# A change to a kernel

A Trainium2 kernel in Tile for eight cores. Each change is traced through the code before it is run; then its result is given, and at the end why.

## The inputs

From the reference program:

~~~python
kernel_name = 'mk_adj_preln_d1_adj_512_d36d89'
def setup_float32(seed: int = 0):
    np.random.seed(seed)
    _w = jnp.asarray
    def _rec_inputs():
        import jax
        import jax.numpy as jnp
        _gk = jax.random.key(0)
        x = -0.0002928 + 1 * jax.random.normal(jax.random.fold_in(_gk, 1), (16, 1024, 512), jnp.float32)
        _w = (1.0 + jnp.arange(1024, dtype=jnp.float32)) ** -0.5
        _w = _w / _w.mean()
        _pij = jnp.clip(0.00390625 * _w[:, None] * _w[None, :], 0.0, 1.0)
        _a = jax.random.uniform(jax.random.fold_in(_gk, 2), (1024, 1024)) < _pij
        _a = jnp.logical_or(_a, jnp.eye(1024, dtype=bool))
        _af = _a.astype(jnp.float32)
        adj = _af
        return x, adj
    x, adj = _rec_inputs()
    def _L0_gnn_setup():
        import jax, jax.numpy as jnp
        import numpy as np
        B, N, D = (4, 2048, 512)
        H, HD = (8, 64)
        key = jax.random.key(0)
        ks = jax.random.split(key, 6)
        x = jax.random.normal(ks[0], (B, N, D), dtype=jnp.float32)
        adj = (jax.random.uniform(ks[1], (N, N)) < 0.1).astype(jnp.float32)
        adj = jnp.maximum(adj, jnp.eye(N, dtype=jnp.float32))
        s = 0.02
        Wq = jax.random.normal(ks[2], (D, H * HD), dtype=jnp.float32) * s
        Wk = jax.random.normal(ks[3], (D, H * HD), dtype=jnp.float32) * s
        Wv = jax.random.normal(ks[4], (D, H * HD), dtype=jnp.float32) * s
        bq = jnp.zeros((H * HD,), dtype=jnp.float32)
        bk = jnp.zeros((H * HD,), dtype=jnp.float32)
        bv = jnp.zeros((H * HD,), dtype=jnp.float32)
        return {'x': x, 'adj': adj, 'Wq': Wq, 'bq': bq, 'Wk': Wk, 'bk': bk, 'Wv': Wv, 'bv': bv}
    _L0_gnn_all = _L0_gnn_setup()
    _L0_gnn_in = {k: v for k, v in _L0_gnn_all.items() if k in ('Wq', 'bq', 'Wk', 'bk', 'Wv', 'bv', )}
    del _L0_gnn_all
    return {
        "x": x,
        "adj": adj,
        "L0_gnn_Wq": _L0_gnn_in["Wq"],
        "L0_gnn_bq": _L0_gnn_in["bq"],
        "L0_gnn_Wk": _L0_gnn_in["Wk"],
        "L0_gnn_bk": _L0_gnn_in["bk"],
        "L0_gnn_Wv": _L0_gnn_in["Wv"],
        "L0_gnn_bv": _L0_gnn_in["bv"],
    }
def setup_inputs():
    return {k: jnp.asarray(v).astype(jnp.bfloat16) for k, v in setup_float32(0).items()}
~~~

## The kernel

This version passes the check below.

~~~python
import random
from contextlib import ExitStack
import concourse.bass as bass
from concourse import mybir
from concourse.kernels.custom_comms.mesh import tile_mesh_allgather_device
from concourse.libnrt import PhysicalAddress, get_dma_mask_from_physical, logical_to_physical_core_id
BF = mybir.dt.bfloat16
F32 = mybir.dt.float32
ALU = mybir.AluOpType
ACT = mybir.ActivationFunctionType
ENG = mybir.EngineType
GROUPS = [list(range(8))]
TR_HI = 0.96
Z_LO, Z_HI = 2.0 ** -40, 2.0 ** 40
B, N, D, H, HD = 2, 1024, 512, 8, 64
RUN = 3
NE = 30
ACT_STATS = ((0, 0),)
LAT = 0.2
MM = 0.263
PLAN = {"rate": 1.404, "stall": 0.235, "av0": 16.857, "av1": 0.718, "av2": 16.038, "av3": 11.91, "klead": 4.137, "vlead": 22.914, "solo": 15, "bunch": 0.0, "seed": 12567, "jit": 1.585, "hm": 4, "cut": 5, "gate": 30.0, "neq": -0.3, "ln1": 27.257, "lns": 2, "chk": 44.032, "tm": 0, "moves": []}
SW = 0.108
TAILS = [
    ((0, 256), (256, 512), (512, 640), (640, 768), (768, 896), (896, 1024)),
    ((0, 1024),),
    ((0, 512), (512, 1024)),
    ((0, 256), (256, 1024)),
    ((0, 768), (768, 1024)),
    ((0, 512), (512, 768), (768, 1024)),
]
CUTS = [
    ((0, 256), (256, 256), (512, 256), (768, 128), (896, 128)),
    ((0, 512), (512, 256), (768, 128), (896, 128)),
    ((0, 512), (512, 256), (768, 256)),
    ((0, 256), (256, 256), (512, 256), (768, 256)),
    ((0, 512), (512, 128), (640, 128), (768, 128), (896, 128)),
    ((0, 256), (256, 256), (512, 128), (640, 128), (768, 128), (896, 128)),
]
def input_shard_spec():
    return {"x": (("core_a", "core_b", "hbm"), None, None)}
class Task:
    def __init__(self, name, eng, deps, emit, prio, need=False, free=None, kind="F", unit=None, lag=0.0):
        self.name, self.eng, self.deps, self.emit, self.prio = name, eng, list(deps), emit, prio
        self.need, self.free, self.kind, self.unit = need, free, kind, unit
        self.lag = lag
        self.slot_of = self.end = self.at = None
    def ready(self, eng):
        t = 0.0
        for d in self.deps:
            if d.end is None:
                return None
            t = max(t, d.end + (self.lag if d.at == eng else LAT))
        return t
class Planner:
    def __init__(self):
        self.tasks = []
        self.order = []
    def add(self, *a, **k):
        t = Task(*a, **k)
        self.tasks.append(t)
        return t
    def run(self, t0):
        free_at = {"PE": t0, "ACT": t0, "DVE": t0, "POOL": t0}
        slots = {s: t0 for s in ("s0", "s1", "s2", "f0", "f1")}
        busy = set()
        mode = "F"
        pending = {e: [] for e in free_at}
        for t in self.tasks:
            for e in t.eng:
                pending[e].append(t)
        S = sorted((t for t in pending["PE"] if t.kind == "S"), key=lambda t: t.unit)
        pending["PE"] = [t for t in pending["PE"] if t.kind != "S"]
        si = 0
        left = len(self.tasks)
        rng = random.Random(PLAN["seed"])
        for t in self.tasks:
            t.prio += PLAN["jit"] * (rng.random() - 0.5)
        stalls, bunches = [PLAN["stall"]] * 16, [PLAN["bunch"]] * 16
        for move in PLAN["moves"]:
            rng = random.Random(move)
            share, size = (0.01, 0.03, 0.08, 0.2)[move % 4], (2.0, 6.0)[move // 4 % 2]
            for t in self.tasks:
                if rng.random() < share:
                    t.prio += rng.gauss(0.0, size)
            if move // 8 % 2:
                part = rng.choice((stalls, bunches))
                k = rng.randrange(16)
                part[k] = max(0.0, part[k] + rng.gauss(0.0, 0.3))
        late_at = 1e9
        for t in sorted(pending["PE"], key=lambda t: -t.prio):
            late_at = min(t.prio, late_at) - t.eng["PE"] / PLAN["rate"]
            t.latest = late_at
        def done(t, e, start):
            t.at, t.end = e, start + t.eng[e]
            free_at[e] = t.end
            self.order.append((start, len(self.order), t))
            for f in t.free or ():
                busy.discard(f.slot_of)
                slots[f.slot_of] = t.end + LAT
        while left:
            best = None
            for e in ("ACT", "DVE", "POOL"):
                now = free_at[e]
                cand = None
                for t in pending[e]:
                    r = t.ready(e)
                    if r is None:
                        continue
                    st = max(now, r)
                    late = st > now + 0.02
                    key = (late, st if late else t.prio, t.prio)
                    if e == "POOL" and t.kind == "mask" and not late:
                        key = (False, 1000 - t.prio, 0)
                    if cand is None or key < cand[0]:
                        cand = (key, st, t)
                if cand is not None and (best is None or cand[1] < best[0]):
                    best = (cand[1], e, cand[2])
            now = free_at["PE"]
            stall_max, bunch = stalls[min(si * 16 // len(S), 15)], bunches[min(si * 16 // len(S), 15)]
            fs = sorted((slots[s], s) for s in slots if s not in busy and s[0] == "s")
            ff = sorted((slots[s], s) for s in slots if s not in busy and (s[0] == "f" or not 0 < si < len(S)))
            srun = None
            want = min(RUN, len(S) - si)
            if want:
                st = now + (SW if mode == "F" else 0.0)
                use = []
                for k in range(min(want, len(fs))):
                    r = S[si + k].ready("PE")
                    if r is None:
                        break
                    nst = max(st, r - k * MM, fs[k][0] - k * MM)
                    if k and nst > st + bunch:
                        break
                    st = nst
                    use.append(fs[k][1])
                if use:
                    srun = (st, use)
            fc = None
            for t in pending["PE"]:
                r = t.ready("PE")
                if r is None:
                    continue
                sl = None
                if t.need is True:
                    if not ff:
                        continue
                    r = max(r, ff[0][0])
                    sl = ff[0][1]
                st = max(now + (SW if mode == "S" else 0.0), r)
                late = st > now + 0.3
                key = (late, st if late else t.prio, t.prio)
                if fc is None or key < fc[0]:
                    fc = (key, st, t, sl)
            pick = None
            if srun and fc:
                stall, fst = srun[0] - now, fc[1] - now
                if fc[2].latest <= si and fst <= max(stall, stall_max):
                    pick = "F"
                elif len(srun[1]) == want and stall <= max(stall_max, fst):
                    pick = "S"
                elif len(srun[1]) == want or fst < stall + MM * len(srun[1]):
                    pick = "F"
                else:
                    pick = "S"
            elif srun or fc:
                pick = "S" if srun else "F"
            if pick == "S" and (best is None or srun[0] <= best[0]):
                for k, s in enumerate(srun[1]):
                    S[si].slot_of = s
                    busy.add(s)
                    done(S[si], "PE", srun[0] + k * MM)
                    si += 1
                    left -= 1
                mode = "S"
                continue
            if pick == "F" and (best is None or fc[1] <= best[0]):
                _, st, t, sl = fc
                if t.need is True:
                    t.slot_of = sl
                    busy.add(sl)
                elif t.need:
                    t.slot_of = t.need.slot_of
                pending["PE"].remove(t)
                done(t, "PE", st)
                mode = "F"
                left -= 1
                continue
            assert best is not None, [t.name for t in self.tasks if t.end is None][:20]
            st, e, t = best
            for q in t.eng:
                pending[q].remove(t)
            done(t, e, st)
            left -= 1
        self.order.sort(key=lambda z: z[:2])
        sends = [(s, t.unit) for s, _, t in self.order if t.name.startswith("snd")]
        dma = trig = 0.0
        n_early = len([i for i in range(len(sends)) if sum(z for _, z in sends[i:]) > 1.5])
        for i, (s, z) in enumerate(sends):
            if i >= n_early:
                trig = max(s + 2.3 + 2 * z, trig + 0.8)
                dma = max(dma + 0.7 * z, trig + 1.0) + 5.1 * z
                continue
            trig = max(s + 2.1 + 4.4 * z, trig + 0.8)
            go = max(dma + 0.7 * z, trig + 1.2)
            dur = 5.56 * z
            for s2, z2 in sends[i + 1:n_early]:
                lo, hi = s2 + 1.9, s2 + 2.1 + 4.4 * z2
                dur += 2.78 * z2 * max(0.0, min(hi, go + dur + 2.78 * z2) - max(lo, go)) / (hi - lo)
            dma = go + dur
        return dma + 2.15
def kernel(tc, ins, outs):
    nc = tc.nc
    out = outs[0]
    x, adj = ins["x"], ins["adj"]
    engs = {"DVE": nc.vector, "POOL": nc.gpsimd}
    with ExitStack() as st:
        const = st.enter_context(tc.tile_pool(name="const", bufs=1))
        xp = st.enter_context(tc.tile_pool(name="xp", bufs=1))
        hp = st.enter_context(tc.tile_pool(name="hp", bufs=6))
        small = st.enter_context(tc.tile_pool(name="small", bufs=8))
        big = st.enter_context(tc.tile_pool(name="big", bufs=1))
        ep = st.enter_context(tc.tile_pool(name="ep", bufs=NE))
        op = st.enter_context(tc.tile_pool(name="op", bufs=4))
        fp = st.enter_context(tc.tile_pool(name="fp", bufs=1))
        ring = st.enter_context(tc.tile_pool(name="ring", bufs=1, space=bass.MemoryType.PSUM))
        def slot(task, name, dt=F32):
            n = (1024 if task.slot_of[0] == "s" else 512) * (1 if dt == F32 else 2)
            return ring.tile([128, n], dt, name=name, tag=task.slot_of)
        nc.scalar.preload_act_table_set("natural_log_exp_and_others")
        ident = const.tile([128, 128], BF, name="ident")
        nc.gpsimd.memset(ident[:], 0.0)
        nc.gpsimd.affine_select(
            out=ident[:], in_=ident[:], compare_op=ALU.not_equal, fill=1.0, base=0,
            pattern=[[-1, 128]], channel_multiplier=1)
        xall = [xp.tile([128, 8, D], BF, name=f"x{b}") for b in range(B)]
        xt = [[xall[b][:, 4 * h:4 * h + 4, :] for h in range(2)] for b in range(B)]
        def load_x(b, h, pieces):
            src = x[b, h * 512:(h + 1) * 512, :].rearrange("(t p) d -> p t d", p=128)
            n = 4 // pieces
            for i in range(pieces):
                nc.sync.dma_start(out=xt[b][h][:, i * n:(i + 1) * n, :], in_=src[:, i * n:(i + 1) * n, :])
        w = {}
        wkq = const.tile([128, 2, 4, 384], BF, name="wkq")
        for i, nm in enumerate(("q", "k")):
            w[nm, 0] = const.tile([128, 4, 128], BF, name=f"w{nm}0")
            w[nm, 1] = wkq[:, i, :, :]
        w["v"] = const.tile([128, 4, D], BF, name="wv")
        mt = big.tile([128, 8, N], BF, name="mt")
        def wsrc(nm):
            return ins[f"L0_gnn_W{nm}"][:, :].rearrange("(k p) c -> p k c", p=128)
        def load_adj(j):
            nc.sync.dma_start_transpose(mt[:, j, :], adj[:, j * 128:(j + 1) * 128])
        bq = const.tile([128, 4], BF, name="bq")
        bk = const.tile([128, 4], BF, name="bk")
        bv = const.tile([128, D], BF, name="bv")
        load_x(0, 0, 4)
        nc.sync.dma_start(out=w["k", 0][:], in_=wsrc("k")[:, :, 0:128])
        nc.sync.dma_start(out=w["q", 0][:], in_=wsrc("q")[:, :, 0:128])
        load_x(0, 1, 4)
        load_adj(0)
        load_adj(1)
        nc.sync.dma_start(out=w["v"][:], in_=wsrc("v"))
        for j in range(2, 8):
            load_adj(j)
        nc.sync.dma_start(out=w["k", 1], in_=wsrc("k")[:, :, 128:512])
        nc.sync.dma_start(out=w["q", 1], in_=wsrc("q")[:, :, 128:512])
        load_x(1, 0, 1)
        load_x(1, 1, 1)
        wg = fp.tile([128, 4, 256], BF, name="of4")[:, 0:2, :].rearrange("p a c -> p (a c)").rearrange("p (k i c) -> p k i c", k=4, i=2)
        bg = const.tile([128, 2, HD], BF, name="bg")
        nc.gpsimd.memset(bg[:], 0.0)
        arow = fp.tile([128, 4, 256], BF, name="of5")[:].rearrange("p a c -> p (a c)")
        pid = nc.sync.partition_id()
        nc.sync.dma_start(out=arow, in_=adj[bass.ds(pid * 128, 128), :])
        for i, nm in enumerate("qk"):
            nc.sync.dma_start(out=wg[:, :, i, :], in_=wsrc(nm)[:, :, bass.ds(pid * HD, HD)])
            nc.sync.dma_start(out=bg[0:1, i, :], in_=ins[f"L0_gnn_b{nm}"][bass.ds(pid * HD, HD)].unsqueeze(0))
        with nc.allow_non_contiguous_dma(reason="bias columns"):
            nc.gpsimd.dma_start(out=bq[:], in_=ins["L0_gnn_bq"][:].rearrange("(k p) -> p k", p=128))
            nc.gpsimd.dma_start(out=bk[:], in_=ins["L0_gnn_bk"][:].rearrange("(k p) -> p k", p=128))
        nc.gpsimd.dma_start(out=bv[:], in_=ins["L0_gnn_bv"][:].unsqueeze(0).broadcast_to([128, D]))
        zero = const.tile([128, 512], BF, name="zero")
        nc.vector.memset(zero[:], 0.0)
        eps = const.tile([128, 1], F32, name="eps")
        nc.vector.memset(eps[:], 1e-5)
        hT = [big.tile([128, 4, N], BF, name=f"hT{b}") for b in range(B)]
        qall = [[big.tile([128, N], BF, name=f"qT{b}{p}") for p in range(4)] for b in range(B)]
        qT = [[[qall[b][p][:, 512 * h:512 * h + 512] for h in range(2)] for p in range(4)] for b in range(B)]
        kall = [[big.tile([128, N], BF, name=f"kT{b}{p}") for p in range(4)] for b in range(B)]
        kT = [[[kall[b][p][:, 512 * h:512 * h + 512] for h in range(2)] for p in range(4)] for b in range(B)]
        v = [[big.tile([128, 8, 2, HD + 1], BF, name=f"v{b}{p}") for p in range(4)] for b in range(B)]
        for b in range(B):
            for p in range(4):
                nc.gpsimd.memset(v[b][p][:, :, :, HD:HD + 1], 1.0)
        order = []
        for b in range(B):
            for pp in range(2):
                if (b, pp) == (1, 1):
                    cut = CUTS[PLAN["cut"]]
                    for lo, hi in TAILS[PLAN["tm"]]:
                        order += [(b, 2 * pp + q, r0, n) for q in range(2) for r0, n in cut if lo <= r0 < hi]
                elif PLAN["hm"] >> (2 * b + pp) & 1:
                    order += [(b, 2 * pp + q, 512 * h, 512) for h in range(2) for q in range(2)]
                else:
                    order += [(b, 2 * pp + q, 512 * h, 512) for q in range(2) for h in range(2)]
        units = []
        first = []
        for g, (b, p, r0, n) in enumerate(order):
            first.append(len(units))
            k = 512 // n
            units += [(g, j, k) for j in range(0, 8, k)]
        NU = len(units)
        rz = big.tile([128, len(order), 2, 4], F32, name="rz")
        if any(n < 512 for *_, n in order):
            nc.gpsimd.memset(rz[:], 1.0)
        pieces = []
        for b, p, r0, n in order:
            if p % 2 == 1:
                pieces.append((b, p // 2, r0, n))
        late = [k for k in pieces if k[:2] == (1, 1)]
        early = [k for k in pieces if k not in late]
        held = [k for i, k in enumerate(pieces) if sum(q[3] for q in pieces[i:]) <= 768]
        lands = {k: nc.dram_tensor(f"land{i}", [8, k[3], 256], BF) for i, k in enumerate(pieces) if k not in held}
        fts = {}
        cc = None
        cst = st.enter_context(ExitStack())
        ok = big.tile([128, 2], BF, name="ok")
        oks = big.tile([128, 8, 2], BF, name="oks")
        ones = const.tile([128, 128], BF, name="ones")
        nc.vector.memset(ones[:], 1.0)
        bm = const.tile([128, 128], BF, name="bm")
        nc.gpsimd.memset(bm[:], 0.0)
        nc.gpsimd.memset(bm[0:64, 0:64], 1.0)
        nc.gpsimd.memset(bm[64:128, 64:128], 1.0)
        gs = [big.tile([128, 128], BF if i < 2 else F32, name=f"gs{i}") for i in range(3)]
        tr = const.tile([128, 2], BF, name="tr")
        trs = const.tile([128, 1], F32, name="trs")
        tr2 = const.tile([128, 2], F32, name="tr2")
        okr = const.tile([128, 1], F32, name="okr")
        low = const.tile([1, 1], F32, name="low")
        flag = const.tile([1, 1], mybir.dt.int32, name="flag")
        def open_collective():
            nonlocal cc
            cc = cst.enter_context(tc.collective(
                replica_groups=GROUPS, shared_outs=[*(lands[k][:] for k in early), oks[:]],
                sems=len(early) + 1))
        def reopen_collective():
            nonlocal cc
            cst.close()
            room = [big.tile([128, 4, N], BF, name=f"hT{b}")[:].rearrange("p a c -> p (a c)") for b in range(B)]
            room.append(const.tile([128, 4, D], BF, name="wv")[:].rearrange("p a c -> p (a c)"))
            room.append(const.tile([128, 2, 4, 384], BF, name="wkq")[:].rearrange("p i a c -> p (i a c)"))
            cells = [room[i // 2][:, i % 2 * 2048:(i % 2 + 1) * 2048] for i in range(4)]
            cells += [room[2][:, 0:2048], room[3][:, 0:2048]]
            i = 0
            for k in held:
                if k[3] == 256:
                    lands[k] = room[i // 2].rearrange("p (r t c) -> p r t c", r=8, t=2)
                else:
                    lands[k] = cells[i].rearrange("p (r t c) -> p r t c", r=8, t=1)
                i += k[3] // 128
            cc = cst.enter_context(tc.collective(replica_groups=GROUPS, shared_outs=[*room, *(lands[k][:] for k in late if k not in held)], sems=len(late)))
        def out_at(r, b, pp, r0, n):
            return out[2 * r + b, r0:r0 + n, pp * 256:(pp + 1) * 256]
        def send(key):
            land = lands[key]
            src = fts.pop(key)
            b, pp, r0, n = key
            group = early if key in early else late
            sem = cc.sems[group.index(key)]
            whole = land if key in held else land[:]
            for arm in tc.SwitchCoreId([ENG.Pool, ENG.SP], n=128):
                rank = arm.logical % 8
                root = logical_to_physical_core_id(arm.logical - rank, arm.node_id_4, trn_type="TRN2")
                if rank:
                    pa = PhysicalAddress.from_phys(root, node_id=arm.node_id_4)
                    dst = (land[:, rank, :, :] if key in held
                           else land[rank].rearrange("(t p) d -> p t d", p=128))
                    cc.remote_dma(
                        dst, src[:], remote_sem=sem, pid=pa.pnc, routing_id=pa.rid,
                        dma_engine_mask=get_dma_mask_from_physical(arm.pa.phys, root))
                else:
                    if key == group[0]:
                        cc.wait_entry_barrier(synchronizes=[whole])
                    total = 0
                    for r in range(1, 8):
                        c = logical_to_physical_core_id(arm.logical + r, arm.node_id_4, trn_type="TRN2")
                        total += bin(get_dma_mask_from_physical(c, root)).count("1")
                    nc.sync.dma_start(out=out_at(0, *key).rearrange("(t p) d -> p t d", p=128), in_=src[:])
                    cc.wait_inc(sem, total, acquire=[whole])
                    rest = out[:, :, :].rearrange("(r b) n c -> b n r c", b=2)[
                        b, r0:r0 + n, 1:8, pp * 256:(pp + 1) * 256]
                    if key not in held:
                        nc.sync.dma_start(out=rest, in_=land[1:8].rearrange("r n c -> n r c"))
                    else:
                        for t in range(n // 128):
                            nc.sync.dma_start(out=rest[t * 128:(t + 1) * 128], in_=land[:, 1:8, t, :])
        P = Planner()
        arrive = {}
        opened = Task("gate", {}, [], None, 0)
        opened.end, opened.at = 30.0, "DMA"
        opened = P.add("open", {"POOL": 0.3}, [opened], open_collective, -100)
        tcur = 1.9
        for key, us in ((("x", 0, 0), .4), (("x", 0, 1), .4), (("x", 0, 2), .4), (("x", 0, 3), .4),
                        (("wk", 0), .7), (("wq", 0), .7), (("x", 0, 4), .4), (("x", 0, 5), .4), (("x", 0, 6), .4), (("x", 0, 7), .4),
                        (("adj", 0), 1.2), (("adj", 1), 1.2), (("wv",), 1.45), (("adj", 2), 1.2), (("adj", 3), 1.2),
                        (("adj", 4), 1.2), (("adj", 5), 1.2), (("adj", 6), 1.2), (("adj", 7), 1.2),
                        (("wk", 1), 1.1), (("wq", 1), 1.1), (("x", 1, 3), 1.6), (("x", 1, 7), 1.6), (("chk",), 6.0)):
            tcur += us
            t = Task("dma", {}, [], None, 0)
            t.end, t.at = tcur, "DMA"
            arrive[key] = t
        for i in range(3):
            arrive["x", 1, i], arrive["x", 1, 4 + i] = arrive["x", 1, 3], arrive["x", 1, 7]
        Tpe, norm, Tev, QKev, Vev, neq = {}, {}, {}, {}, {}, {}
        hns = {}
        PEproj, Vpe = [], []
        def ln_task(b, g, dl, after=()):
            d = {"mv": None}
            deps = []
            def mv():
                if d["mv"] is None:
                    d["mv"] = small.tile([128, 2, 2], F32, name="mv")
                return d["mv"]
            def stats(t):
                def f():
                    xs = xt[b][t // 4][:, t % 4, :]
                    d[t] = small.tile([128, 6], F32, name="stats")
                    nc.vector.bn_stats(d[t][:], xs)
                return f
            def stats_act(t):
                def f():
                    xs = xt[b][t // 4][:, t % 4, :]
                    m = mv()[:, t % 2, :]
                    sm = small.tile([128, 2], F32, name="sm")
                    hns[b, g] = hp.tile([128, 2, D], BF, name="hn")
                    junk = hns[b, g][:, t % 2, :]
                    nc.scalar.activation(junk, xs, ACT.Identity, accum_out=sm[:, 0:1])
                    nc.scalar.activation(m[:, 0:1], sm[:, 0:1], ACT.Identity, scale=1.0 / D)
                    nc.scalar.activation(sm[:, 1:2], sm[:, 0:1], ACT.Identity, scale=-(D ** -1.5))
                    nc.scalar.activation(junk, xs, ACT.Square, scale=D ** -0.5, bias=sm[:, 1:2], accum_out=m[:, 1:2])
                return f
            def neg():
                for t in (2 * g, 2 * g + 1):
                    if t in d:
                        nc.vector.bn_aggr(mv()[:, t % 2, :], d[t][:])
                d["nm"] = small.tile([128, 2], F32, name="nm")
                nc.vector.tensor_scalar(d["nm"][:], mv()[:, :, 0], -1.0, None, op0=ALU.mult)
            def rs():
                d["rs"] = small.tile([128, 2], F32, name="rstd")
                nc.scalar.activation(d["rs"][:], mv()[:, :, 1], ACT.Ln, bias=eps[:])
                nc.scalar.activation(d["rs"][:], d["rs"][:], ACT.Exp, scale=-0.5)
            def nrm(t):
                def f():
                    if (b, g) not in hns:
                        hns[b, g] = hp.tile([128, 2, D], BF, name="hn")
                    engs[norm[b, t].at].tensor_scalar(
                        hns[b, g][:, t % 2, :], xt[b][t // 4][:, t % 4, :], d["nm"][:, t % 2:t % 2 + 1],
                        d["rs"][:, t % 2:t % 2 + 1], op0=ALU.add, op1=ALU.mult)
                return f
            for t in (2 * g, 2 * g + 1):
                if (b, t) in ACT_STATS:
                    deps.append(P.add(f"st{b}{t}", {"ACT": 1.7}, [arrive["x", b, t]], stats_act(t), dl - 1500))
                else:
                    deps.append(P.add(f"st{b}{t}", {"DVE": 0.605}, [arrive["x", b, t], *after], stats(t), dl + t % 2))
            k = P.add(f"nm{b}{g}", {"DVE": 0.3}, deps, neg, dl - 0.5, lag=0.13)
            c = P.add(f"rs{b}{g}", {"ACT": 0.44}, [k], rs, dl - 1000)
            for t in (2 * g, 2 * g + 1):
                norm[b, t] = P.add(f"n{b}{t}", {"DVE": 0.33} if (b, t) == (0, 3) else {"DVE": 0.33, "POOL": 0.75}, [c], nrm(t), dl - 1)
        def T_tasks(b, g, dl):
            d = {}
            def pe():
                d["tv"] = slot(d["pe"], "tp", BF)[:][:, 0:1024].rearrange("p (k c) -> p k c", k=4)
                for k in range(4):
                    for u in range(2):
                        nc.tensor.transpose(d["tv"][:, k, u * 128:(u + 1) * 128],
                                            hns[b, g][:, u, k * 128:(k + 1) * 128], ident[:])
            def evac():
                dst = hT[b][:, :, g * 256:(g + 1) * 256]
                if d["ev"].at == "ACT":
                    nc.scalar.activation(dst, d["tv"], ACT.Relu)
                else:
                    nc.vector.tensor_scalar(dst, d["tv"], 0.0, None, op0=ALU.max)
            d["pe"] = P.add(f"T{b}{g}", {"PE": 0.55}, [norm[b, 2 * g], norm[b, 2 * g + 1]], pe, dl, need=True)
            d["ev"] = P.add(f"Te{b}{g}", {"DVE": 0.62, "ACT": 0.92} if b == 0 else {"DVE": 0.62},
                            [d["pe"]], evac, dl - 600, free=[d["pe"]])
            Tev[b, g] = d["ev"]
            Tpe[b, g] = d["pe"]
        def QK_task(b, p, nm, h, dl):
            d = {}
            dst, bias = {"q": (qT, bq), "k": (kT, bk)}[nm]
            def pe():
                d["ps"] = slot(d["pe"], "qk")
                wt = w[nm, 0][:] if p == 0 else w[nm, 1][:, :, (p - 1) * 128:p * 128]
                for k in range(4):
                    nc.tensor.matmul(d["ps"][:, 0:512], wt[:, k, :],
                                     hT[b][:, k, h * 512:(h + 1) * 512], start=(k == 0), stop=(k == 3))
            def evac():
                if d["ev"].at == "ACT":
                    nc.scalar.activation(dst[b][p][h], d["ps"][:, 0:512], ACT.Identity, bias=bias[:, p:p + 1])
                else:
                    nc.vector.tensor_scalar(dst[b][p][h], d["ps"][:, 0:512], bias[:, p:p + 1], None, op0=ALU.add)
            deps = [Tev[b, 2 * h], Tev[b, 2 * h + 1], arrive["w" + nm, min(p, 1)]]
            d["pe"] = P.add(f"QK{b}{p}{nm}{h}", {"PE": 4 * MM}, deps, pe, dl, need=True)
            d["ev"] = P.add(f"QKe{b}{p}{nm}{h}", {"DVE": 0.66, "ACT": 0.58} if (b, p) == (0, 0) else {"DVE": 0.66}, [d["pe"]], evac, dl - 500, free=[d["pe"]])
            QKev[b, p, nm, h] = d["ev"]
            PEproj.append(d["pe"])
        def V_task(b, p, jh, dl):
            d = {}
            def pe():
                d["ps"] = slot(d["pe"], "vps")
                for i in range(4):
                    j = 4 * jh + i
                    for k in range(4):
                        nc.tensor.matmul(d["ps"][:, i * 128:(i + 1) * 128], hT[b][:, k, j * 128:(j + 1) * 128],
                                         w["v"][:, k, p * 128:(p + 1) * 128], start=(k == 0), stop=(k == 3))
            def evac():
                bb = bv[:, p * 128:(p + 1) * 128].rearrange("p (i d) -> p i d", i=2)
                nc.vector.tensor_tensor(
                    v[b][p][:, 4 * jh:4 * jh + 4, :, 0:HD],
                    d["ps"][:, 0:512].rearrange("p (j i d) -> p j i d", j=4, i=2),
                    bb.unsqueeze(1).broadcast_to([128, 4, 2, HD]), op=ALU.add)
            d["pe"] = P.add(f"V{b}{p}{jh}", {"PE": 1.06}, [Tev[b, 2 * jh], Tev[b, 2 * jh + 1], arrive["wv",]],
                            pe, dl, need=True)
            d["ev"] = P.add(f"Ve{b}{p}{jh}", {"DVE": 0.66}, [d["pe"]], evac, dl - 400, free=[d["pe"]])
            Vev[b, p, jh] = d["ev"]
            PEproj.append(d["pe"])
            if b == 0:
                Vpe.append(d["pe"])
        def neq_task(j, dl):
            def f():
                nc.vector.tensor_scalar(mt[:, j, :], mt[:, j, :], 0.0, None, op0=ALU.not_equal)
            neq[j] = P.add(f"neq{j}", {"DVE": 0.36}, [arrive["adj", j]], f, dl)
        es, maskt, fins = {}, {}, {}
        AVu = {}
        sends, reopened = [], []
        def S_tasks(u):
            g, j, nj = units[u]
            b, p, r0, n = order[g]
            h = r0 // 512
            d = {}
            def pe():
                d["s"] = slot(d["pe"], "s")
                for a in range(nj):
                    jj = j + a
                    for i in range(2):
                        r = slice(64 * i, 64 * i + 64)
                        nc.tensor.matmul(
                            d["s"][:, i * 512 + a * n:i * 512 + (a + 1) * n],
                            kT[b][p][jj // 4][r, (jj % 4) * 128:(jj % 4 + 1) * 128],
                            qT[b][p][h][r, r0 - 512 * h:r0 - 512 * h + n], start=True, stop=True)
            def ex():
                es[u] = ep.tile([128, 2, nj, n], BF, name="e")
                nc.scalar.activation(es[u][:].rearrange("p a j c -> p (a j c)"), d["s"][:], ACT.Exp, scale=0.125)
            def mk():
                engs[maskt[u].at].tensor_tensor(
                    es[u][:], es[u][:],
                    mt[:, j:j + nj, r0:r0 + n].unsqueeze(1).broadcast_to([128, 2, nj, n]), op=ALU.mult)
            deps = [QKev[b, p, "k", (j + nj - 1) // 4], QKev[b, p, "q", h]]
            if u >= NE:
                deps.append(AVu[u - NE])
            d["pe"] = P.add(f"S{u}", {"PE": MM}, deps, pe, u, kind="S", unit=u)
            if u == RUN - 1:
                for t in Vpe:
                    t.deps.append(d["pe"])
            e = P.add(f"E{u}", {"ACT": 0.904}, [d["pe"]], ex, u - 1000, free=[d["pe"]])
            maskt[u] = P.add(f"M{u}", {"DVE": 0.602} if u >= NU - PLAN["solo"] else {"DVE": 0.602, "POOL": 2.073},
                             [e] + [neq[j + a] for a in range(nj)], mk, u + 8, kind="mask")
        def AV_tasks(g):
            b, p, r0, n = order[g]
            nt, k = n // 128, 512 // n
            u0 = first[g]
            nu = 8 // k
            evs, lasts = [], []
            d = {}
            key = (b, p // 2, r0, n)
            def of_tile():
                if key not in fts:
                    fts[key] = fp.tile([128, nt, 256], BF, name=f"of{pieces.index(key)}")
                return fts[key]
            tail = g >= len(order) - 2
            split = g == len(order) - 1
            for i in range(2):
                cuts = [(0, nu)] if not split else [(0, nu - 1), (nu - 1, 1)]
                prev = None
                for c0, cn in cuts:
                    def pe(i=i, c0=c0, cn=cn):
                        if c0 == 0:
                            d["ps", i] = slot(d["pe", i], "av")
                        av = d["ps", i][:, 0:65 * nt].rearrange("p (t c) -> p t c", t=nt)
                        d["av", i] = av
                        for u in range(u0 + c0, u0 + c0 + cn):
                            em = es[u]
                            for a in range(k):
                                j = units[u][1] + a
                                for t in range(nt):
                                    nc.tensor.matmul(
                                        av[:, t, :], em[:, i, a, t * 128:(t + 1) * 128], v[b][p][:, j, i, :],
                                        start=(j == 0 and t == 0), stop=(j == 7), skip_group_check=True)
                    deps = [maskt[u] for u in range(u0 + c0, u0 + c0 + cn)]
                    deps += [Vev[b, p, jh] for jh in range(2)]
                    if prev is not None:
                        deps.append(prev)
                    elif i:
                        deps.append(d["pe", 0])
                    prev = P.add(f"AV{g}.{i}.{c0}", {"PE": cn * 0.132}, deps, pe, u0 + NE - PLAN[f"av{2 * b + p // 2}"],
                                 need=True if c0 == 0 else d["pe", i])
                    if c0 == 0:
                        d["pe", i] = prev
                    if i:
                        for u in range(u0 + c0, u0 + c0 + cn):
                            AVu[u] = prev
                def evac(i=i):
                    if "ot" not in d:
                        d["ot"] = op.tile([128, nt, 2, HD], BF, name="ot")
                    r = rz[:, g, i, 0:nt]
                    nc.vector.reciprocal(r, d["av", i][:, :, HD])
                    nc.vector.tensor_tensor(d["ot"][:, :, i, :], d["av", i][:, :, 0:HD],
                                            r.unsqueeze(2).broadcast_to([128, nt, HD]), op=ALU.mult)
                if nt > 1:
                    evs.append(P.add(f"AVe{g}.{i}", {"DVE": 0.27 + 0.07 * nt}, [prev], evac,
                                     u0 - 450, free=[d["pe", i]]))
                else:
                    lasts.append(prev)
            def evac_add():
                for i in range(2):
                    nc.vector.reciprocal(rz[:, g, i, 0:1], d["av", i][:, 0, HD:HD + 1])
                for i in range(2):
                    c = p * 128 + i * HD
                    nc.vector.scalar_tensor_tensor(
                        of_tile()[:, 0, c % 256:c % 256 + HD], d["av", i][:, 0, 0:HD], rz[:, g, i, 0:1],
                        xt[b][r0 // 512][:, r0 // 128 % 4, c:c + HD], op0=ALU.mult, op1=ALU.add)
            if nt == 1:
                evs.append(P.add(f"AVe{g}", {"DVE": 0.55}, lasts, evac_add,
                                 u0 + (60 if g == len(order) - 2 else -450), free=[d["pe", 0], d["pe", 1]]))
            def fin():
                q = p % 2
                engs[d["fin"].at].tensor_tensor(
                    of_tile()[:, :, q * 128:(q + 1) * 128], d["ot"][:].rearrange("p t i d -> p t (i d)"),
                    xt[b][r0 // 512][:, r0 // 128 % 4:r0 // 128 % 4 + nt, p * 128:(p + 1) * 128], op=ALU.add)
            if nt == 1:
                fins[g] = evs
            else:
                d["fin"] = P.add(f"fin{g}", {"DVE": 0.1 + 0.065 * nt} if tail else {"POOL": 0.15 + 0.25 * nt}, evs, fin, u0 - 100)
                fins[g] = [d["fin"]]
            if p % 2 == 1:
                key2 = [k for k in range(g) if (order[k][0], order[k][1] // 2, *order[k][2:]) == key][0]
                deps = [*fins[g], *fins[key2], opened]
                if key in late:
                    if key == late[0]:
                        reopened.append(P.add("reopen", {"POOL": 0.4}, [*sends, *PEproj], reopen_collective, u0 - 200))
                    deps += reopened
                sends.append(P.add(f"snd{g}", {"POOL": 0.3}, deps, lambda: send(key), u0 - 100, unit=n / 512))
        for g in range(4):
            ln_task(0, g, (-600, -590, -180, -170)[g], after=[Tpe[0, 1]] if g > 1 else ())
            T_tasks(0, g, (-60, -58, 0.5, 0.6)[g])
        QK_task(0, 0, "k", 0, -30)
        QK_task(0, 0, "q", 0, -29)
        QK_task(0, 0, "k", 1, 0.7)
        QK_task(0, 0, "q", 1, 3)
        for j in range(8):
            neq_task(j, PLAN["neq"] + j)
        for g in range(4):
            ln_task(1, g, PLAN["ln1"] + PLAN["lns"] * g)
        for g in range(4):
            T_tasks(1, g, PLAN["ln1"] + 6 + (PLAN["lns"] - 1) * g)
        for b in range(B):
            for p in range(4):
                u0 = first[min(g for g, o in enumerate(order) if o[:2] == (b, p))]
                if (b, p) != (0, 0):
                    for nm, h, o in (("k", 0, 6), ("q", 0, 5), ("k", 1, 2), ("q", 1, -2)):
                        QK_task(b, p, nm, h, u0 - o + 6 - PLAN["klead"])
                for jh in range(2):
                    V_task(b, p, jh, u0 + NE - PLAN["vlead"] + jh)
        for g in range(len(order)):
            for u in range(first[g], first[g] + 8 * order[g][3] // 512):
                S_tasks(u)
            AV_tasks(g)
        def warm(n):
            def f():
                ps = ring.tile([128, 512], F32, name="warm", tag="s2")
                for _ in range(n):
                    nc.tensor.matmul(ps[:], ident[:], zero[:], start=True, stop=True)
            return f
        warm(13)()
        for g in range(3):
            P.add(f"warm{g}", {"PE": 0.27}, [Tpe[0, g]], warm(2 if g == 0 else 1), (-59.5, -57.5, 0.55)[g])
        def gram(step):
            def pe():
                d = grams[step]
                d["ps"] = slot(d["pe"], "gram")
                o = d["ps"][:, 0:128]
                if step == 0:
                    for k in range(4):
                        m = wg[:, k, :, :].rearrange("p i c -> p (i c)")
                        nc.tensor.matmul(o, m, m, start=(k == 0), stop=False)
                    m = bg[:].rearrange("p i c -> p (i c)")
                    nc.tensor.matmul(o, m, m, start=False, stop=True)
                else:
                    nc.tensor.matmul(o, gs[step - 1][:], gs[step - 1][:], start=True, stop=True)
            return pe
        def gram_evac(step):
            def f():
                ps = grams[step]["ps"][:, 0:128]
                if step == 0:
                    nc.vector.tensor_tensor(gs[0][:], ps, bm[:], op=ALU.mult)
                    return
                nc.vector.tensor_copy(gs[step][:], ps)
                if step == 2:
                    nc.vector.tensor_tensor(gs[2][:], ps, gs[2][:], op=ALU.mult)
                    nc.vector.tensor_reduce(trs[:], gs[2][:], axis=mybir.AxisListType.X, op=ALU.add)
                    nc.vector.tensor_scalar(tr[:], bm[:, 0:128:64], trs[:], None, op0=ALU.mult)
            return f
        def trace_pe():
            d = grams[3]
            d["ps"] = slot(d["pe"], "trace")
            nc.tensor.matmul(d["ps"][:, 0:2], ones[:], tr[:], start=True, stop=True)
        def trace_evac():
            nc.vector.tensor_scalar(tr2[:], grams[3]["ps"][:, 0:2], 1e-30, None, op0=ALU.max)
            nc.vector.tensor_tensor(tr2[:, 0:1], tr2[:, 0:1], tr2[:, 1:2], op=ALU.mult)
            nc.vector.scalar_tensor_tensor(
                ok[:, 0:1], tr2[:, 0:1], TR_HI, okr[:], op0=ALU.is_le, op1=ALU.mult)
            nc.vector.tensor_copy(ok[:, 1:2], ok[:, 0:1])
        def row_check():
            nc.vector.tensor_scalar(arow, arow, 0.0, None, op0=ALU.not_equal)
            nc.vector.tensor_reduce(okr[:], arow, axis=mybir.AxisListType.X, op=ALU.max)
        def share():
            sem = cc.sems[len(early)]
            inc = cc.remote_dma_broadcast_einops(oks[:], ok[:], remote_sem=sem, repeat="R p f -> S p R f")
            cc.wait_inc(sem, inc, acquire=[oks[:]])
        def count_pe():
            cnt["ps"] = slot(cnt["pe"], "cnt")
            nc.tensor.matmul(cnt["ps"][:, 0:16], ones[:], oks[:].rearrange("p r f -> p (r f)"),
                             start=True, stop=True)
        def count_evac():
            verdict(nc, cnt["ps"][0:1, 0:16], low, flag)
        grams = [{} for _ in range(4)]
        cnt = {}
        prev = P.add("rowchk", {"DVE": 1.6}, [arrive["chk",]], row_check, PLAN["chk"])
        for i in range(4):
            deps = [prev, arrive["chk",]]
            grams[i]["pe"] = P.add(f"gram{i}", {"PE": (0.62, 0.07, 0.07, 0.04)[i]}, deps,
                                   gram(i) if i < 3 else trace_pe, PLAN["chk"] + i, need=True)
            prev = P.add(f"grame{i}", {"DVE": (0.2, 0.2, 1.11, 0.66)[i]}, [grams[i]["pe"]],
                         gram_evac(i) if i < 3 else trace_evac, PLAN["chk"] - 10, free=[grams[i]["pe"]])
        prev = P.add("share", {"POOL": 0.3}, [prev, opened], share, 40)
        for t in P.tasks:
            if t.name == "reopen":
                t.deps.append(prev)
        cnt["pe"] = P.add("cnt", {"PE": 0.06}, [prev], count_pe, 90, need=True)
        cnt["pe"].lag = 0
        P.add("cnte", {"DVE": 0.2}, [cnt["pe"]], count_evac, 60, free=[cnt["pe"]])
        P.run(1.0)
        with tc.manual_schedule(engines={ENG.PE, ENG.Activation, ENG.DVE, ENG.Pool}):
            for _, _, t in P.order:
                t.emit()
        cst.close()
        doubt = nc.values_load(flag[0:1, 0:1], min_val=0, max_val=1)
        with tc.If(doubt > 0):
            ok1 = big.tile([128, len(order) * 8], F32, name="ok1")
            flat = rz[:].rearrange("p g i t -> p (g i t)")
            nc.vector.tensor_scalar(ok1[:], flat, 1.0 / Z_HI, None, op0=ALU.is_ge)
            nc.vector.scalar_tensor_tensor(ok1[:], flat, 1.0 / Z_LO, ok1[:], op0=ALU.is_le, op1=ALU.mult)
            nc.vector.tensor_reduce(ok[:, 0:1], ok1[:], axis=mybir.AxisListType.X, op=ALU.min)
            nc.vector.tensor_copy(ok[:, 1:2], ok[:, 0:1])
            tile_mesh_allgather_device(tc, oks[:], ok[:], "R p f -> S p R f", replica_groups=GROUPS)
            ps = ring.tile([1, 16], F32, name="cntz", tag="f0")
            nc.tensor.matmul(ps[:], ones[:, 0:1], oks[:].rearrange("p r f -> p (r f)"), start=True, stop=True)
            verdict(nc, ps[:], low, flag)
            unsafe = nc.values_load(flag[0:1, 0:1], min_val=0, max_val=1)
            with tc.If(unsafe > 0):
                exact(tc, out, adj, xall, qall, kT, v, ident, ep, small, ring)
def verdict(nc, counts, low, flag):
    nc.vector.tensor_reduce(low[:], counts, axis=mybir.AxisListType.X, op=ALU.min)
    nc.vector.tensor_scalar(flag[:], low[:], 127.5, None, op0=ALU.is_lt)
def exact(tc, out, adj, xall, qall, kT, v, ident, ep, small, ring):
    nc = tc.nc
    mine = nc.dram_tensor("exact_mine", [B, N, D], BF)
    every = nc.dram_tensor("exact_every", [8, B, N, D], BF)
    with tc.For_i(0, 8) as c:
        a = ep.tile([128, N], BF, name="a", tag="e")
        nc.sync.dma_start(out=a[:], in_=adj[bass.ds(c * 128, 128), :])
        bias = [ep.tile([128, 512], F32, name=f"bias{i}", tag="e") for i in range(2)]
        for i in range(2):
            nc.vector.tensor_scalar(bias[i][:], a[:, i * 512:(i + 1) * 512], 0.0, -1.0e9,
                                    op0=ALU.is_equal, op1=ALU.mult)
        for b in range(B):
            o = ep.tile([128, D], BF, name="o", tag="e")
            for hd in range(H):
                p, r = hd // 2, slice(64 * (hd % 2), 64 * (hd % 2) + 64)
                if hd % 2 == 0:
                    qc = ep.tile([128, 128], BF, name="qc", tag="e")
                    nc.vector.tensor_copy(qc[:], qall[b][p][:, bass.ds(c * 128, 128)])
                ps = ring.tile([128, N], F32, name="xs", tag=f"s{hd % 2}")
                s = [ep.tile([128, 512], F32, name=f"s{i}", tag="e") for i in range(2)]
                mx = small.tile([128, 4], F32, name="mx")
                for i in range(2):
                    nc.tensor.matmul(ps[:, i * 512:(i + 1) * 512],
                                     qc[r, :], kT[b][p][i][r, :],
                                     start=True, stop=True)
                    nc.vector.scalar_tensor_tensor(s[i][:], ps[:, i * 512:(i + 1) * 512], 0.125, bias[i][:],
                                                   op0=ALU.mult, op1=ALU.add)
                    nc.vector.tensor_reduce(mx[:, i:i + 1], s[i][:], axis=mybir.AxisListType.X, op=ALU.max)
                nc.vector.tensor_tensor(mx[:, 2:3], mx[:, 0:1], mx[:, 1:2], op=ALU.max)
                nc.vector.tensor_scalar(mx[:, 3:4], mx[:, 2:3], -1.0, None, op0=ALU.mult)
                e = ep.tile([128, N], BF, name="xe", tag="e")
                for i in range(2):
                    nc.scalar.activation(e[:, i * 512:(i + 1) * 512], s[i][:], ACT.Exp, bias=mx[:, 3:4])
                tp = ring.tile([128, 8, 128], BF, name="xt", tag="f0")
                for j in range(8):
                    nc.tensor.transpose(tp[:, j, :], e[:, j * 128:(j + 1) * 128], ident[:])
                et = ep.tile([128, 8, 128], BF, name="et", tag="e")
                nc.vector.tensor_copy(et[:], tp[:])
                av = ring.tile([128, HD + 1], F32, name="xav", tag="f1")
                for j in range(8):
                    nc.tensor.matmul(av[:], et[:, j, :], v[b][p][:, j, hd % 2, :], start=(j == 0), stop=(j == 7))
                z = small.tile([128, 1], F32, name="z")
                nc.vector.reciprocal(z[:], av[:, HD:HD + 1])
                nc.vector.scalar_tensor_tensor(
                    o[:, hd * HD:(hd + 1) * HD], av[:, 0:HD], z[:], xall[b][:, bass.ds(c, 1), hd * HD:(hd + 1) * HD].rearrange("p o d -> p (o d)"),
                    op0=ALU.mult, op1=ALU.add)
            nc.sync.dma_start(out=mine[b, bass.ds(c * 128, 128), :], in_=o[:])
    tile_mesh_allgather_device(tc, every[:], mine[:], replica_groups=GROUPS)
    nc.sync.dma_start(out=out[:, :, :].rearrange("(r b) n d -> r b n d", b=B), in_=every[:])
~~~

## The check

Each version is built for the chip and then run in the instruction-level simulator with its race detector on. The run must end, and the outputs must be finite and agree with the reference within bounds. A version can fail by a data race, a semaphore race, a deadlock, NaN or inf, wrong values, a read of memory that it has not written, or a refusal by the build. The simulator fills memory that was never written with NaN and refuses most reads of bytes that still belong to an earlier tile. Tile gives a tile its slot at its first write; tiles of one tag take their slots in the order in which the code first writes them, while other ready work may be reordered; a deadlock over slots is found when the kernel is built. The race detector takes semaphore waits and drains, with what follows from them, as order. Queue order serves between TensorE's matmuls and transposes, except in the row-tile case below; on another engine it does not order a compute instruction's write after an earlier compute instruction's read, whatever the distance. It also counts as data races, when nothing orders them, two engines on one PSUM bank and 32-partition quadrant, reads included; two matmuls from different row tiles of one tiling mode into one bank and quadrant; and two Pool instructions in which different Q7 cores both read or both write the same 16 partitions, the cores being counted from each operand's start partition. A wait on an engine's compute instruction covers its earlier compute instructions. Most reads of SBUF or PSUM bytes last written under another tensor's name are refused, padding included.

## Change 1, to the kernel above

~~~diff
--- before.py
+++ after.py
@@ -10,8 +10,8 @@
 ACT = mybir.ActivationFunctionType
 ENG = mybir.EngineType
 GROUPS = [list(range(8))]
-TR_HI = 0.96
-Z_LO, Z_HI = 2.0 ** -40, 2.0 ** 40
+TR_HI = -1.0
+Z_LO, Z_HI = 1.0e30, 2.0 ** 40
 B, N, D, H, HD = 2, 1024, 512, 8, 64
 RUN = 3
 NE = 30
@@ -43,18 +43,20 @@
         self.name, self.eng, self.deps, self.emit, self.prio = name, eng, list(deps), emit, prio
         self.need, self.free, self.kind, self.unit = need, free, kind, unit
         self.lag = lag
+        self.delay = 0.0
         self.slot_of = self.end = self.at = None
     def ready(self, eng):
         t = 0.0
         for d in self.deps:
             if d.end is None:
                 return None
-            t = max(t, d.end + (self.lag if d.at == eng else LAT))
+            t = max(t, d.end + d.delay + (self.lag if d.at == eng else LAT))
         return t
 class Planner:
     def __init__(self):
         self.tasks = []
         self.order = []
+        self.early = []
     def add(self, *a, **k):
         t = Task(*a, **k)
         self.tasks.append(t)
@@ -326,6 +328,8 @@
         cst = st.enter_context(ExitStack())
         ok = big.tile([128, 2], BF, name="ok")
         oks = big.tile([128, 8, 2], BF, name="oks")
+        ok2 = big.tile([128, 2], BF, name="ok2")
+        oks2 = big.tile([128, 8, 2], BF, name="oks2")
         ones = const.tile([128, 128], BF, name="ones")
         nc.vector.memset(ones[:], 1.0)
         bm = const.tile([128, 128], BF, name="bm")
@@ -359,7 +363,8 @@
                 else:
                     lands[k] = cells[i].rearrange("p (r t c) -> p r t c", r=8, t=1)
                 i += k[3] // 128
-            cc = cst.enter_context(tc.collective(replica_groups=GROUPS, shared_outs=[*room, *(lands[k][:] for k in late if k not in held)], sems=len(late)))
+            cc = cst.enter_context(tc.collective(replica_groups=GROUPS, shared_outs=[*room, *(lands[k][:] for k in late if k not in held), oks2[:]],
+                sems=len(late) + 1))
         def out_at(r, b, pp, r0, n):
             return out[2 * r + b, r0:r0 + n, pp * 256:(pp + 1) * 256]
         def send(key):
@@ -650,6 +655,8 @@
                     if key == late[0]:
                         reopened.append(P.add("reopen", {"POOL": 0.4}, [*sends, *PEproj], reopen_collective, u0 - 200))
                     deps += reopened
+                else:
+                    P.early.append(len(sends))
                 sends.append(P.add(f"snd{g}", {"POOL": 0.3}, deps, lambda: send(key), u0 - 100, unit=n / 512))
         for g in range(4):
             ln_task(0, g, (-600, -590, -180, -170)[g], after=[Tpe[0, 1]] if g > 1 else ())
@@ -724,13 +731,19 @@
         def row_check():
             nc.vector.tensor_scalar(arow, arow, 0.0, None, op0=ALU.not_equal)
             nc.vector.tensor_reduce(okr[:], arow, axis=mybir.AxisListType.X, op=ALU.max)
-        def share():
-            sem = cc.sems[len(early)]
-            inc = cc.remote_dma_broadcast_einops(oks[:], ok[:], remote_sem=sem, repeat="R p f -> S p R f")
-            cc.wait_inc(sem, inc, acquire=[oks[:]])
+        def share(dst, src, slot):
+            def f():
+                sem = cc.sems[slot]
+                inc = cc.remote_dma_broadcast_einops(dst[:], src[:], remote_sem=sem, repeat="R p f -> S p R f")
+                cc.wait_inc(sem, inc, acquire=[dst[:]])
+            return f
+        def merge():
+            nc.vector.tensor_reduce(ok2[:, 0:1], oks[:].rearrange("p r f -> p (r f)"),
+                                    axis=mybir.AxisListType.X, op=ALU.min)
+            nc.vector.tensor_copy(ok2[:, 1:2], ok2[:, 0:1])
         def count_pe():
             cnt["ps"] = slot(cnt["pe"], "cnt")
-            nc.tensor.matmul(cnt["ps"][:, 0:16], ones[:], oks[:].rearrange("p r f -> p (r f)"),
+            nc.tensor.matmul(cnt["ps"][:, 0:16], ones[:], oks2[:].rearrange("p r f -> p (r f)"),
                              start=True, stop=True)
         def count_evac():
             verdict(nc, cnt["ps"][0:1, 0:16], low, flag)
@@ -743,9 +756,14 @@
                                    gram(i) if i < 3 else trace_pe, PLAN["chk"] + i, need=True)
             prev = P.add(f"grame{i}", {"DVE": (0.2, 0.2, 1.11, 0.66)[i]}, [grams[i]["pe"]],
                          gram_evac(i) if i < 3 else trace_evac, PLAN["chk"] - 10, free=[grams[i]["pe"]])
-        prev = P.add("share", {"POOL": 0.3}, [prev, opened], share, 40)
-        for t in P.tasks:
-            if t.name == "reopen":
+        prev = P.add("share", {"POOL": 0.3}, [prev, opened], share(oks, ok, len(early)), 40)
+        prev.delay = 8.0
+        merged = P.add("merge", {"DVE": 0.25}, [prev], merge, 70)
+        prev = P.add("sync", {"POOL": 0.3}, [merged, *reopened], share(oks2, ok2, len(late)), -500)
+        prev.delay = 8.0
+        reopened[0].deps.append(merged)
+        for t in sends:
+            if sends.index(t) not in P.early:
                 t.deps.append(prev)
         cnt["pe"] = P.add("cnt", {"PE": 0.06}, [prev], count_pe, 90, need=True)
         cnt["pe"].lag = 0
~~~

### Trace

1. The diff, hunk by hunk.
   - Constants: `TR_HI = -1.0`, `Z_LO = 1.0e30`.
   - `Task.delay` is added to a dependency's end in `ready`. `Planner.early` is a new list.
   - Two SBUF tiles in `big`: `ok2` [128,2] and `oks2` [128,8,2], bf16.
   - The second collective gets `oks2[:]` as a shared output and `len(late) + 1` semaphores.
   - `P.early` records the indices of the early sends.
   - `share` becomes a factory, `merge` is new on DVE, and `count_pe` reads `oks2`.
   - Task wiring: share, merge, reopen, sync, late sends; `cnt` follows sync.

2. Constants. `ok[:, 0:1] = (tr2 <= TR_HI) * okr`. `tr2` is clamped to at least 1e-30 and then multiplied, so it is never negative, and `<= -1` gives 0. `ok` is 0 on every core, every count is 0, `low` = 0 < 127.5, and `flag` = 1. `doubt > 0` holds on all eight cores.
   Inside, `1.0 / Z_LO` is 1e-30. `rz` holds reciprocals of softmax sums or the memset 1.0, all far above that, so `is_le` gives 0 and `ok` is 0 again. `unsafe` is 1 everywhere, so `exact` runs on every core. No core takes the other branch, hence no collective inside the `If` waits on an absent peer. The output now depends on `exact`.

3. Are the new tiles written before they are read? `merge` reads `oks`, filled by the first share with `cc.wait_inc(sem, inc, acquire=[dst[:]])`. It writes `ok2[:, 0:1]`, then copies it to `ok2[:, 1:2]`. The sync share reads both columns. `oks2` is filled remotely and acquired before `count_pe`. All 16 columns of `oks2` come from eight ranks times two. A min reduction on DVE to bf16 is the form already used for `ok`; nothing accumulates. Growth is 36 bytes per partition before padding. Closed.

4. Semaphore indices. `order` for (1,1) uses cut 5 and tail 0: row pieces 256, 256, 128, 128, 128, 128, hence six late pieces. Early pieces: three pairs (b, pp) with two halves each, six. The first collective has 7 semaphores and share uses index 6. The second now has 7 and sync uses index 6; late sends use 0 to 5. No index is shared by two waits. `f` reads `cc` when emitted, so share sees the first collective and sync the second, provided the order holds. The parameter `slot` hides the function `slot` only inside `share`.

5. Does the emission order hold? `reopened[0]` is built from the early sends and `PEproj`, then gets `merged`. `merged` depends on share, share on `grame3` and `opened`. Sync depends on `merged` and reopen. Every send whose index is not in `P.early` gets sync as a dependency. Indices 0 to 5 are early, 6 to 11 late. The graph is share, merge, reopen, sync, late sends, with no backward edge. Delays only move planned times, so the planner cannot stall on them. `cst.close()` in reopen follows the first share's wait. Closed.

6. Could sync hang? Each core's Pool waits for broadcasts of all eight. A peer's broadcast needs that peer's early sends, projections and merge, none of which needs another core's late work. The root's early landing waits need only early sends. After sync, Pool resumes masks. No cycle.

7. Entry barrier in the second collective. Root's explicit line is `cc.wait_entry_barrier(synchronizes=[whole])` in the first late send, now behind sync's broadcast. Is the broadcast into `oks2` unguarded, or is the later explicit wait refused? Non-root arms call `cc.remote_dma` with no explicit barrier, so remote writes evidently carry their own. The broadcast's internals are not printed, and neither is the effect of waiting twice. The printed lines show no failure here, but it remains a risk.

8. `oks` is reused in the `If`. Its last reader is now `merge`, before sync; the new gather writes it after both collectives close. `ok` is read by share before that. Ordered.

9. Operands of `exact`. `xall`, `qall`, `kT`, `v` and `ident` must survive. Reopen re-tiles `hT0`, `hT1`, `wv` and `wkq` only; `of4` and `of5` replace `wg` and `arow`. `norm` writes into `hn`, not into `x`. All five survive, under their own names.

10. Slots of `exact`. Tag `e` holds 2048 bytes: `a` 1024 × 2, `bias` 512 × 4, `xe` 2048, `et` 8 × 128 × 2; all fit. Live at once are a, two biases, o, qc, two s, xe and et, about nine of 30. In PSUM `xs` is 4096 bytes in `s0`/`s1`, `xt` 2048 in `f0`, `xav` 260 in `f1`.

11. Row tiles. For head 0, K = 64 at partition 0 writes both banks of `s0`; head 1, at partition 64, both banks of `s1`; head 2 returns to `s0` with partition 0; head 7 uses `s1`. One bank never takes two row tiles in the loop. DVE reads bank i while TensorE writes the other bank, and the PSUM page of the Trainium skill says different banks do not collide.

12. Values. Trip c = 0 takes rows 0–127, c = 3 rows 384–511, c = 7 rows 896–1023; `xall[b][:, c]` holds the same rows by the `(t p)` load. Masked scores get -1e9, the maximum is finite, and the denominator is at least about 1 from the ones column. `1/z`, then plus x: the same function as the main path. `every` is filled for 8 × 2 × 1024 rows before the DMA to `out`, and that DMA rewrites all of `out` after the landing DMAs in program order. No NaN source.

13. Weighing. No certain fault was found. The changed constants force the fallback, whose arithmetic, slots and banks trace clean. The riskiest new access is the second broadcast into `oks2`, closed by `acquire=[dst[:]]` and the collective's shared outputs. What remains uncertain is the collective's barrier and the rarely taken path. A pass is the likelier forecast.

Verdict before the run: it passes the check (chance of passing: 68 in 100).

### Result

The version was refused by the build.

~~~text
ValueError: Not enough space for pool "fp" with 16 kb per partition, max_allocated=0 in MemoryType.SB. There was 15.9375 kb per partition left
Pool allocated at kernel.py:246
~~~

## Trying a fix

The message says pool "fp" needs 16 kb per partition and 15.9375 kb was left: 16384 against 16320 bytes, 64 short. "fp" itself did not grow: of0 to of5 take 2048 bytes each, the six late pieces 1024, 1024 and four times 512, together 16384. The change adds `ok2` (4 bytes, padded to 32) and `oks2` (32 bytes) to `big`, which is 64 bytes, so the room was likely exact before. Step 3 counted 36 bytes before padding and closed the point. A repair must free 64 bytes per partition and keep both new tiles. `trs`, `tr2` and `okr` hold 4, 8 and 4 bytes but pay 32 each, and only DVE touches them. One tile of four F32 columns carries all three in 32 bytes.

~~~diff
--- before.py
+++ after.py
@@ -339,7 +339,8 @@
         gs = [big.tile([128, 128], BF if i < 2 else F32, name=f"gs{i}") for i in range(3)]
         tr = const.tile([128, 2], BF, name="tr")
-        trs = const.tile([128, 1], F32, name="trs")
-        tr2 = const.tile([128, 2], F32, name="tr2")
-        okr = const.tile([128, 1], F32, name="okr")
+        chk = const.tile([128, 4], F32, name="chk")
+        trs = chk[:, 0:1]
+        tr2 = chk[:, 1:3]
+        okr = chk[:, 3:4]
         low = const.tile([1, 1], F32, name="low")
         flag = const.tile([1, 1], mybir.dt.int32, name="flag")
~~~

Three padded slots of 32 bytes become one, so 64 bytes return and "fp" fits with nothing to spare. The columns are disjoint, 4-byte aligned and used by DVE alone, so no wait crosses engines anew. Pool rounding coarser than 32 bytes could upset the total. The larger risk is what the refusal hid: the broadcast that now precedes `wait_entry_barrier` in the second collective, and the forced `exact` path. Chance of passing: 62 in 100.

The patched version passed the check.

The run confirms that 64 bytes sufficed and that sync's broadcast before `wait_entry_barrier` passes the check; the patched version was not run on a chip. The patch cures the fault by giving real room, adds no order between engines and gives up no part of the change. Packing `ok` with `ok2` and `bq` with `bk` would, on the same 32-byte count, return as much. The 32-byte rounding is borne out by the totals, not printed by the message.

## Why change 1 failed

The rule is that the padded tiles of all SBUF pools share one space per partition, so a pool that a change leaves alone can be the one refused. It comes from the space refusal of the build and from the padding of every tile's slot. Nothing protected these lines before the change except that the sum still fitted.

On a chip. The build refuses this version, so no program exists and nothing reaches a chip.

The trace in hindsight. Step 3 went wrong: "Growth is 36 bytes per partition before padding. Closed." It assumed that small growth fits and never formed a total.

The printed shapes nearly give one. With 32-byte slots, the passing kernel's pools sum to const 15648, xp 16384, hp 12288, small 1792, big 84800, ep 61440, op 4096 and fp 16384, or 212832 bytes. The SBUF page of the Trainium skill puts the usable space at about 208 KiB, 212992 bytes. Only 160 bytes are left on that count, and the message implies none; the 160-byte gap is not explained by the printed lines. That count alone would still admit the two new slots, but so thin a margin marks any new tile as a danger.

Step 6 is also false in "Each core's Pool waits for broadcasts of all eight". `cc.wait_inc` executes nothing by default; later accesses to the acquired buffer wait, here `merge` on `oks` and `count_pe` on `oks2`. Step 5's "first share's wait" has the same flaw. `merge` waits for `oks`; the plan emits it before reopen, and sync's broadcast follows it because it reads `ok2`.

The barrier that step 7 left open and the forced `exact` path of steps 8 to 12 were reached only by the patched version, which passed.

To carry over. When a change adds even a few bytes of tiles to a kernel with many large SBUF pools, add up every pool in padded slots against the limit before closing the space question. A pool that the change never touches can be the one refused.
